# A change to a kernel

A Trainium2 kernel in Tile for eight cores. Each change is traced through the code before it is run; then its result is given, and at the end why.

## The inputs

From the reference program:

~~~python
kernel_name = 'mk_cond_resid_d1_seqx_r2_9e0c90'
_drawn_inputs = setup_float32
def setup_float32(seed: int=0):
    np.random.seed(seed)
    _w = jnp.asarray
    def _rec_inputs():
        import jax
        import jax.numpy as jnp
        _rk = jax.random.key(0)
        x = -0.0003929 + 0.9999 * jax.random.normal(jax.random.fold_in(_rk, 1), (2, 2048, 512), jnp.float32)
        _lenS = 2048 - jax.random.randint(jax.random.fold_in(_rk, 7), (2,), 0, max(1, 2048 // 4) + 1, jnp.int32)
        _lenS2 = 2048 - jax.random.randint(jax.random.fold_in(_rk, 8), (2,), 0, max(1, 2048 // 4) + 1, jnp.int32)
        cond_2048 = 0.00782532 + 1.00527 * jax.random.normal(jax.random.fold_in(_rk, 11), (2, 1024), jnp.float32)
        return (x, cond_2048)
    x, cond_2048 = _rec_inputs()
    def _L0_cond_setup():
        import jax, jax.numpy as jnp
        import numpy as np
        B, S, D_MODEL, D_INNER, D_STATE = (4, 2048, 512, 1024, 16)
        key = jax.random.key(0)
        ks = jax.random.split(key, 12)
        inp = {'x': jax.random.normal(ks[0], (B, S, D_MODEL), jnp.float32), 't_emb': jax.random.normal(ks[1], (B, D_INNER), jnp.float32), 'W_in': jax.random.normal(ks[2], (2 * D_INNER, D_MODEL), jnp.float32) * 0.02, 'W_conv': jax.random.normal(ks[3], (D_INNER, 1, 4), jnp.float32) * 0.1, 'b_conv': jnp.zeros((D_INNER,), jnp.float32), 'ln_g': jnp.ones((D_INNER,), jnp.float32), 'ln_b': jnp.zeros((D_INNER,), jnp.float32), 'W_xproj': jax.random.normal(ks[4], (3 * D_STATE, D_INNER), jnp.float32) * 0.02, 'W_dt': jax.random.normal(ks[5], (D_STATE, D_STATE), jnp.float32) * 0.01, 'b_dt': jax.random.uniform(ks[6], (D_STATE,), jnp.float32) * 0.1, 'A_log': jax.random.normal(ks[7], (D_STATE,), jnp.float32) * 0.1, 'D': jnp.ones((D_INNER,), jnp.float32) * 0.1, 'W_out': jax.random.normal(ks[8], (D_MODEL, D_INNER), jnp.float32) * 0.02}
        return inp
    _L0_cond_all = _L0_cond_setup()
    _L0_cond_in = {k: v for k, v in _L0_cond_all.items() if k in ('W_in', 'W_conv', 'b_conv', 'ln_g', 'ln_b', 'W_xproj', 'W_dt', 'b_dt', 'A_log', 'D', 'W_out')}
    del _L0_cond_all
    return {'x': x, 'cond_2048': cond_2048, 'L0_cond_W_in': _L0_cond_in['W_in'], 'L0_cond_W_conv': _L0_cond_in['W_conv'], 'L0_cond_b_conv': _L0_cond_in['b_conv'], 'L0_cond_ln_g': _L0_cond_in['ln_g'], 'L0_cond_ln_b': _L0_cond_in['ln_b'], 'L0_cond_W_xproj': _L0_cond_in['W_xproj'], 'L0_cond_W_dt': _L0_cond_in['W_dt'], 'L0_cond_b_dt': _L0_cond_in['b_dt'], 'L0_cond_A_log': _L0_cond_in['A_log'], 'L0_cond_D': _L0_cond_in['D'], 'L0_cond_W_out': _L0_cond_in['W_out']}
def setup_float32(seed=0):
    import zlib
    import numpy as np
    out = dict(_drawn_inputs(seed))
    spreads = {'L0_cond_b_conv': (0.0, 0.1),
     'L0_cond_ln_g': (1.0, 0.2),
     'L0_cond_ln_b': (0.0, 0.1),
     'L0_cond_D': (0.10000000149011612, 0.6)}
    factors = {'L0_cond_W_dt': 8.0, 'L0_cond_b_dt': 8.0, 'L0_cond_A_log': 8.0}
    for name, (base, spread) in spreads.items():
        noise = np.random.default_rng([zlib.crc32(name.encode()), seed]).standard_normal(out[name].shape)
        drawn = base * np.exp(spread * noise) if base else spread * noise
        out[name] = jnp.asarray(drawn.astype(out[name].dtype))
    for name, factor in factors.items():
        out[name] = (out[name] * factor).astype(out[name].dtype)
    return out
def setup_inputs():
    return {k: jnp.asarray(v).astype(jnp.bfloat16) for k, v in setup_float32(0).items()}
~~~

## The kernel

This version passes the check below.

~~~python
import concourse.bass as bass
from concourse import mybir
F32 = mybir.dt.float32
F16 = mybir.dt.float16
BF16 = mybir.dt.bfloat16
OP = mybir.AluOpType
AF = mybir.ActivationFunctionType
AX = mybir.AxisListType
S = 2048
DM = 512
CH = 256
NS = 16
TC = 126
T0 = 32
BIG = 60000.0
CHUNKS = [(0, T0)] + [(T0 + TC * i, TC) for i in range(15)] + [(1922, 63), (1985, 63)]
GROUPS = [[0, 1], [2, 3, 4, 5], [6, 7, 8, 9], [10, 11, 12, 13], [14, 15, 16, 17]]
LOCAL_M = 3
BLOCKS = [(0, 512), (512, 512), (1024, 512), (1536, 256), (1792, 128), (1920, 64), (1984, 64)]
DIRECT = (5, 6)
W1 = TC + 1
PH, PL = 4, 2
LAG = {15: (4, 5), 16: (3, 4), 17: (2, 3)}
DPE = 9
def input_shard_spec():
    g = ("core_a", "core_b")
    return {
        "cond_2048": ("hbm", g),
        "L0_cond_W_conv": (g, None, None),
        "L0_cond_b_conv": (g,),
        "L0_cond_ln_g": (g,),
        "L0_cond_ln_b": (g,),
        "L0_cond_D": (g,),
        "L0_cond_W_xproj": (None, g),
    }
def kernel(tc, ins, outs):
    nc = tc.nc
    V, SC, G, PE, SP = nc.vector, nc.scalar, nc.gpsimd, nc.tensor, nc.sync
    out = outs[0]
    x = ins["x"]
    w_in, w_out = ins["L0_cond_W_in"], ins["L0_cond_W_out"]
    pid = nc.partition_id()
    bt = pid % 2
    cg = pid // 2
    import numpy as np
    eye = nc.inline_tensor(np.eye(128, dtype=np.float32), name="eye_c")
    tri = np.zeros((128, 128), np.float16)
    for tau in range(128):
        tri[tau, tau + 1:] = 1.0
    tri_c = nc.inline_tensor(tri, name="tri_c")
    from contextlib import ExitStack
    es = ExitStack()
    with es:
        cp = es.enter_context(tc.tile_pool(name="const", bufs=1))
        wk = es.enter_context(tc.tile_pool(name="work", bufs=2))
        ps = es.enter_context(tc.tile_pool(name="ps", bufs=2, space=bass.MemoryType.PSUM))
        dr = es.enter_context(tc.tile_pool(name="dram", bufs=1, space=bass.MemoryType.DRAM))
        man = tc.manual_schedule(engines={mybir.EngineType.PE, mybir.EngineType.Activation,
                                          mybir.EngineType.DVE, mybir.EngineType.Pool, mybir.EngineType.SP})
        es.enter_context(man)
        xb = x[bass.ds(bt, 1), :, :]
        fr = {}
        def load_x(g):
            cl = GROUPS[g]
            a = CHUNKS[cl[0]][0]
            b = CHUNKS[cl[-1]][0] + CHUNKS[cl[-1]][1]
            w = b - a
            xtok = wk.tile([128, 4, DM], BF16, name="xtok", tag="xt", bufs=3)
            nf = w // 128
            if g == 0:
                for k in range(nf):
                    (SP if k < 2 else SC).dma_start(xtok[:, k, :], xb[0, a + k * 128:a + (k + 1) * 128, :])
                    if k == 0:
                        load_win(0)
            elif nf:
                SP.dma_start(xtok[:, 0:nf, :],
                             xb[:, a:a + nf * 128, :].rearrange("o (n p) d -> p (o n) d", p=128))
            if nf * 128 < w:
                SP.dma_start(xtok[:w - nf * 128, nf, :], xb[0, a + nf * 128:b, :])
            fr[g] = dict(a=a, b=b, w=w, xtok=xtok)
        eye_f = cp.tile([128, 128], F32, name="eye_f")
        SP.dma_start(eye_f[:], eye[:, :])
        warm = cp.tile([128, 1], F32, name="warm")
        V.memset(warm[:], 0.0)
        SC.activation(warm[:], warm[:], AF.Silu)
        win = wk.tile([128, 4, DM], BF16, name="win", tag="xt", bufs=3)
        def load_win(h):
            SP.dma_start(
                win[:, 2 * h:2 * h + 2, :],
                w_in[bass.ds(cg * CH + 1024 * h, CH), :].rearrange("(i p) d -> p i d", p=128))
        load_x(0)
        load_win(1)
        load_x(1)
        def vec(eng, name, src, n=2):
            t = cp.tile([128, n], BF16, name=name + "_b")
            eng.dma_start(t[:], src.rearrange("(i p) -> p i", p=128))
            return t
        wcv_b = cp.tile([128, 2, 4], BF16, name="wcv_b")
        SC.dma_start(wcv_b[:], ins["L0_cond_W_conv"][:, 0, :].rearrange("(i p) k -> p i k", p=128))
        cond_b = vec(SC, "cond", ins["cond_2048"][0, :])
        bconv_b = vec(SC, "bconv", ins["L0_cond_b_conv"][:])
        wx = cp.tile([48, CH], BF16, name="wx")
        SC.dma_start(wx[:], ins["L0_cond_W_xproj"][:, :])
        lg_b = vec(SC, "lg", ins["L0_cond_ln_g"][:])
        lb_b = vec(SP, "lb", ins["L0_cond_ln_b"][:])
        wxd = cp.tile([16, CH], BF16, name="wxd")
        SP.dma_start(wxd[:], ins["L0_cond_W_xproj"][32:48, :])
        wdtT = cp.tile([16, 16], BF16, name="wdtT")
        SP.dma_start(wdtT[:], ins["L0_cond_W_dt"][:, :].rearrange("j k -> k j"))
        bdt_b = cp.tile([128, 16], BF16, name="bdt_b")
        SP.dma_start(bdt_b[:], ins["L0_cond_b_dt"][:].partition_broadcast(128))
        alog = cp.tile([128, 16], BF16, name="alog")
        SP.dma_start(alog[:], ins["L0_cond_A_log"][:].partition_broadcast(128))
        tri_h = cp.tile([128, 128], F16, name="tri_h")
        SP.dma_start(tri_h[:], tri_c[:, :])
        gb_b = cp.tile([128, CH], BF16, name="gb_b")
        dbc = cp.tile([128, CH], BF16, name="dbc")
        dd_b = vec(SP, "dd", ins["L0_cond_D"][:])
        V.memset(gb_b[:], 0.0)
        SP.dma_start(gb_b[0::32, :], ins["L0_cond_ln_g"][:].partition_broadcast(4))
        SP.dma_start(gb_b[1::32, :], ins["L0_cond_ln_b"][:].partition_broadcast(4))
        SP.dma_start(dbc[:], ins["L0_cond_D"][:].partition_broadcast(128))
        eye_b = cp.tile([128, 128], BF16, name="eye_b")
        eye_h = cp.tile([128, 128], F16, name="eye_h")
        ntri = cp.tile([128, 128], F16, name="ntri")
        wcv = cp.tile([128, 2, 4], F32, name="wcv")
        cond = cp.tile([128, 2], F32, name="cond")
        bconv = cp.tile([128, 2], F32, name="bconv")
        lg = cp.tile([128, 2], F32, name="lg")
        lb = cp.tile([128, 2], F32, name="lb")
        lgD = cp.tile([128, 2], F32, name="lgD")
        gbrow = cp.tile([128, 2, CH], F16, name="gbrow")
        an = cp.tile([128, 16], F32, name="an")
        cdiag = cp.tile([128, 2, 4, 128], F16, name="cdiag")
        gdiag = cp.tile([128, 2, 2, 128], F16, name="gdiag")
        winT = cp.tile([128, 4, 4, 128], BF16, name="winT")
        R = cp.tile([128, 2, 56], F16, name="R")
        RK = cp.tile([128, 2, 56], F16, name="RK")
        R2 = cp.tile([128, 2, 2], F16, name="R2")
        ones_h = cp.tile([128, 128], F16, name="ones_h")
        mhalf = cp.tile([128, 4], F32, name="mhalf")
        phalf = cp.tile([128, 4], F32, name="phalf")
        zeros = cp.tile([128, 128], F16, name="zeros")
        xc = cp.tile([128, 2, S], F16, name="xc")
        sg = cp.tile([128, 2, S], F16, name="sg")
        ygt = [cp.tile([128, 1024], F16, name=f"yg{k}") for k in range(3)]
        yg = [ygt[k % 3][:, 0:2 * n].rearrange("p (i t) -> p i t", i=2) for k, (b0, n) in enumerate(BLOCKS)]
        xaug = [cp.tile([128, 512], F16, name=f"xaug{k}") for k in range(6)]
        Mt = [cp.tile([128, NS * W1], F16, name=f"Mt{k}") for k in range(3)]
        ms_t = [cp.tile([128, 4 * W1], F16, name=f"msend{k}") for k in range(2)]
        cols_t = [cp.tile([128, 4, 4, 32], F32, name=f"cols{k}") for k in range(2)]
        q_t = [cp.tile([128, 2, TC + 1], F16, name=f"q{k}") for k in range(2)]
        tot0 = cp.tile([128, 4, 56], F32, name="tot0")
        K1, K2 = tot0[:, 2, :], tot0[:, 3, :]
        send, recv = [], []
        for g, cl in enumerate(GROUPS):
            n = len(cl) + (2 if g == 0 else 0)
            send.append(cp.tile([128, n * 56], F32, name=f"send{g}"))
            if g < 2:
                recv.append(cp.tile([128, 8, n * 56], F32, name=f"recv{g}")[:])
            else:
                recv.append(nc.dram_tensor(f"recv{g}", [128, 8, n * 56], F32)[:, :, :])
        yrecv = [cp.tile([128, 2, 8, n if k in DIRECT else n // 8], F16, name=f"yrecv{k}")
                 for k, (b0, n) in enumerate(BLOCKS)]
        fin = [cp.tile([128, DM], BF16, name=f"fin{k}") for k in range(4)]
        frecv = [nc.dram_tensor(f"frecv{k}", [-(-BLOCKS[k][1] // 128) * 32, 8, DM], BF16) for k in range(DIRECT[0])]
        mrecv = {c: nc.dram_tensor(f"mrecv{c}", [128 if CHUNKS[c][1] == TC else 64, 8, 4 * (CHUNKS[c][1] + 1)], F16)
                 for c in range(LOCAL_M, len(CHUNKS))}
        woutT = cp.tile([128, 8, DM], F16, name="woutT")
        xres = cp.tile([128, len(BLOCKS), DM], BF16, name="xres")
        NG, NB = len(GROUPS), len(BLOCKS)
        cc = es.enter_context(tc.collective(
            replica_groups=[list(range(8))],
            shared_outs=recv + [t[:] for t in yrecv] + [t[:, :, :] for t in frecv]
            + [mrecv[c][:, :, :] for c in mrecv],
            sems=NG + 2 * NB + len(mrecv)))
        sems = list(cc.sems)
        def bcast(dst, src, sem, **kw):
            inc = cc.remote_dma_broadcast_einops(dst, src, remote_sem=sem, **kw)
            cc.wait_inc(sem, inc, acquire=[dst])
        xr0 = wk.tile([128, 2, 512], F16, name="xr", bufs=2)
        G.memset(xr0[:, :, 0:3], 0.0)
        G.memset(send[0][:], 0.0)
        for t in xaug[0:2]:
            G.memset(t[:], 1.0)
        G.memset(zeros[:], 0.0)
        for t in cols_t:
            G.memset(t[:], 0.0)
            G.memset(t[:, 2], 1.0)
        for t in q_t:
            G.memset(t[:, 0, 0:1], BIG)
            G.memset(t[:, 1, 0:1], 0.0)
        for k in range(1, NG):
            G.memset(send[k][:], 0.0)
        for t in xaug[2:]:
            G.memset(t[:], 1.0)
        for t in ms_t:
            G.memset(t[:], 0.0)
        for t in fin[0:2]:
            G.memset(t[:], 0.0)
        V.memset(ones_h[:], 1.0)
        pw = ps.tile([128, 128], F32, name="misc_0", tag="misc", bufs=3)
        for _ in range(18):
            PE.matmul(pw[:], ones_h[:], ones_h[:], start=True, stop=True)
        V.memset(R[:], 0.0)
        V.memset(RK[:], 0.0)
        V.memset(mhalf[:], -0.5)
        V.memset(phalf[:], 0.5)
        V.memset(R[:, :, 48:49], 1.0)
        V.memset(R2[:, :, 0:1], 1.0)
        V.tensor_copy(eye_b[:], eye_f[:])
        V.tensor_copy(eye_h[:], eye_f[:])
        V.tensor_copy(wcv[:], wcv_b[:])
        V.tensor_copy(cond[:], cond_b[:])
        V.tensor_copy(bconv[:], bconv_b[:])
        for i in range(2):
            for k in range(4):
                V.tensor_scalar(cdiag[:, i, k, :], eye_h[:], wcv[:, i, k:k + 1], None, op0=OP.mult)
        def xT_piece(g, n):
            f = fr[g]
            w = f["w"]
            if n == 0:
                f["xT"] = wk.tile([128, 4, 512], BF16, name="xT", bufs=2)
            wn = min(128, w - n * 128)
            pt = ps.tile([128, 4, 128], BF16, name="misc_x", tag="misc", bufs=3)
            for k in range(4):
                PE.transpose(pt[:, k, :wn], f["xtok"][:wn, n, k * 128:(k + 1) * 128], eye_b[:wn, :wn])
            if g == 0 and n == 0:
                V.tensor_copy(f["xT"][:, :, n * 128:n * 128 + wn], pt[:, :, :wn])
            else:
                SC.activation(f["xT"][:, :, n * 128:n * 128 + wn], pt[:, :, :wn], AF.Copy)
        def win_piece(m):
            pt = ps.tile([128, 4, 128], BF16, name="misc_t", tag="misc", bufs=3)
            for k in range(4):
                PE.transpose(pt[:, k, :], win[:, m, k * 128:(k + 1) * 128], eye_b[:])
            if m == 1:
                V.tensor_copy(winT[:, m, :, :], pt[:])
            else:
                SC.activation(winT[:, m, :, :], pt[:], AF.Copy)
        def span(g, h):
            w = fr[g]["w"]
            return (0, w) if h is None else (0, w // 2) if h == 0 else (w // 2, w)
        def proj(g, m, h):
            f = fr[g]
            lo, hi = span(g, h)
            pp = ps.tile([128, 512], F32, name="misc_p", tag="misc", bufs=3)
            for k in range(4):
                PE.matmul(pp[:, :hi - lo], winT[:, m, k, :], f["xT"][:, k, lo:hi], start=k == 0, stop=k == 3)
            return pp, f["a"] + lo, f["a"] + hi
        def xr_piece(g, i, h=None):
            pp, a, b = proj(g, i, h)
            f = fr[g]
            if "xr" not in f:
                f["xr"] = xr0 if g == 0 else wk.tile([128, 2, 512], F16, name="xr", bufs=2)
                if g:
                    p = fr[g - 1]
                    SC.activation(f["xr"][:, :, 0:3], p["xr"][:, :, p["w"]:p["w"] + 3], AF.Copy)
            o = f["xr"][:, i, 3 + a - f["a"]:3 + b - f["a"]]
            if g == 0 and i == 1:
                V.tensor_scalar(o, pp[:, :b - a], cond[:, i:i + 1], None, op0=OP.add)
            else:
                SC.activation(o, pp[:, :b - a], AF.Identity, bias=cond[:, i:i + 1])
        def gate_piece(g, i, h=None):
            pp, a, b = proj(g, 2 + i, h)
            SC.activation(sg[:, i, a:b], pp[:, :b - a], AF.Silu)
        def conv_piece(g, i, h=None):
            f = fr[g]
            lo, hi = span(g, h)
            a, b, w = f["a"] + lo, f["a"] + hi, hi - lo
            pp = ps.tile([128, 512], F32, name="misc_c", tag="misc", bufs=3)
            for k in range(4):
                PE.matmul(pp[:, :w], cdiag[:, i, k, :], f["xr"][:, i, lo + k:hi + k], start=k == 0, stop=k == 3)
            SC.activation(xc[:, i, a:b], pp[:, :w], AF.Silu, bias=bconv[:, i:i + 1])
            if i == 0 and h != 1:
                f["x2"] = wk.tile([128, 2, 512], F16, name="x2", bufs=1)
            if g == 0:
                V.tensor_tensor(f["x2"][:, i, :w], xc[:, i, a:b], xc[:, i, a:b], op=OP.mult)
            elif h == 1:
                SC.activation(f["x2"][:, i, :f["w"]], xc[:, i, f["a"]:f["b"]], AF.Square)
        def stat_piece(g):
            f = fr[g]
            a, x2 = f["a"], f["x2"]
            cl = GROUPS[g]
            nb = len(cl)
            n = nb + (2 if g == 0 else 0)
            pst = ps.tile([128, n, 56], F32, name="misc_s", tag="misc", bufs=3)
            for j, c in enumerate(cl):
                t0, T = CHUNKS[c]
                for i in range(2):
                    PE.matmul(pst[:T, j, 0:51], xc[:, i, t0:t0 + T], R[:, i, 0:51], start=i == 0, stop=i == 1)
                for i in range(2):
                    PE.matmul(pst[:T, j, 51:53], x2[:, i, t0 - a:t0 - a + T], R2[:, i, :], start=i == 0, stop=i == 1)
            sv = send[g][:].rearrange("p (n f) -> p n f", f=56)
            if g == 0:
                for q, W in ((0, R), (1, RK)):
                    for i in range(2):
                        PE.matmul(pst[:, nb + q, :], ones_h[:], W[:, i, :], start=i == 0, stop=i == 1)
                SC.activation(sv[:T0, 0, 0:53], pst[:T0, 0, 0:53], AF.Copy)
                SC.activation(sv[:TC, 1:nb, 0:53], pst[:TC, 1:nb, 0:53], AF.Copy)
                SC.activation(sv[:, nb:, :], pst[:, nb:, :], AF.Copy)
            else:
                k = sum(CHUNKS[c][1] == TC for c in cl)
                if k:
                    SC.activation(sv[:TC, 0:k, 0:53], pst[:TC, 0:k, 0:53], AF.Copy)
                if k < nb:
                    SC.activation(sv[:63, k:, 0:53], pst[:63, k:, 0:53], AF.Copy)
        def front(g):
            if g > 1:
                yield 0
                load_x(g)
                yield 0
                yield 0
                yield 0
            w = fr[g]["w"]
            for n in range((w + 127) // 128):
                yield 512
                xT_piece(g, n)
            for i in range(2):
                for h in range(2):
                    yield 2 * w
                    xr_piece(g, i, h)
            for i in range(2):
                for h in range(2):
                    yield 2 * w
                    conv_piece(g, i, h)
            yield 600
            stat_piece(g)
            yield 0
            yield 0
            bcast(recv[g], send[g][:], sems[g], repeat="R p f -> S p R f")
            yield 0
        def gates(g):
            for i in range(2):
                for h in range(2):
                    yield 2 * sum(CHUNKS[c][1] for c in GROUPS[g])
                    gate_piece(g, i, h)
        grp = {}
        def middle(g):
            yield 0
            cl = GROUPS[g]
            nb = len(cl)
            n = nb + (2 if g == 0 else 0)
            tot = tot0 if g == 0 else wk.tile([128, n, 56], F32, name="tot", bufs=1)
            if g < 2:
                parts = recv[g].rearrange("p (r b) f -> p r b f", b=2)[:, :, bass.ds(bt, 1), :].rearrange("p r b f -> p r (b f)")
            else:
                yield 0
                yield 0
                pt4 = wk.tile([128, 4, n * 56], F32, name="parts", bufs=1)
                SP.dma_start(pt4[:].unsqueeze(2), recv[g].rearrange("p (r b) f -> p r b f", b=2)[:, :, bass.ds(bt, 1), :])
                parts = pt4[:]
                for _ in range(5):
                    yield 0
            V.tensor_reduce(tot[:].rearrange("p n f -> p (n f)"),
                            parts.rearrange("p r f -> p f r"),
                            axis=AX.X, op=OP.add)
            yield 0
            st = wk.tile([128, 8, nb], F32, name="st", tag=f"st{nb}", bufs=2)
            zt = wk.tile([128, nb, 48], F32, name="zt", tag=f"zt{nb}", bufs=1)
            cols = cols_t[g % 2]
            def col(k):
                return st[:, k, :]
            def tot_c(k):
                return tot[:, 0:nb, k]
            def tk(ap):
                return ap.unsqueeze(2).to_broadcast([128, nb, 48])
            def kc(ap):
                return ap.unsqueeze(1).to_broadcast([128, nb, 48])
            nmu = cols[:, 3, 0:nb, 0]
            std = cols[:, 3, 0:nb, 1]
            MU2, VAR, RSTD, Q1, Q2, A0, NRM = range(7)
            V.tensor_scalar(nmu, tot_c(48), -1.0 / 1024, None, op0=OP.mult)
            V.tensor_tensor(col(MU2), nmu, nmu, op=OP.mult)
            V.scalar_tensor_tensor(col(VAR), tot_c(51), 1.0 / 1024, col(MU2), op0=OP.mult, op1=OP.subtract)
            V.tensor_scalar(col(VAR), col(VAR), 0.0, 1e-5, op0=OP.max, op1=OP.add)
            G.tensor_tensor(col(RSTD), col(VAR), mhalf[:, 0:nb], op=OP.pow)
            if g == 0:
                V.tensor_tensor(K2[:, 32:48], K2[:, 32:48], bdt_b[:], op=OP.add)
            V.tensor_tensor(zt[:], tk(nmu), kc(K1[:, 0:48]), op=OP.mult)
            yield 0
            V.tensor_tensor(col(Q1), nmu, tot_c(49), op=OP.mult)
            V.tensor_tensor(zt[:], zt[:], tot[:, 0:nb, 0:48], op=OP.add)
            V.scalar_tensor_tensor(col(Q1), col(Q1), 2.0, tot_c(52), op0=OP.mult, op1=OP.add)
            V.scalar_tensor_tensor(col(Q2), nmu, K1[:, 50:51], tot_c(50), op0=OP.mult, op1=OP.add)
            V.scalar_tensor_tensor(col(Q1), col(MU2), K1[:, 49:50], col(Q1), op0=OP.mult, op1=OP.add)
            yield 0
            if g > 2:
                yield 0
            V.tensor_tensor(zt[:], zt[:], tk(col(RSTD)), op=OP.mult)
            V.tensor_tensor(col(A0), col(Q1), col(RSTD), op=OP.mult)
            V.tensor_tensor(cols[:, 0:3, 0:nb, 0:16], zt[:].rearrange("p n (k s) -> p k n s", s=16),
                            K2[:, 0:48].rearrange("p (k s) -> p k s", s=16).unsqueeze(2)
                            .to_broadcast([128, 3, nb, 16]), op=OP.add)
            V.scalar_tensor_tensor(col(A0), col(Q2), 2.0, col(A0), op0=OP.mult, op1=OP.add)
            yield 0
            th = wk.tile([128, nb, 16], F32, name="th", tag=f"th{nb}", bufs=1)
            SC.activation(th[:], cols[:, 2, 0:nb, 0:16], AF.Tanh)
            V.tensor_tensor(col(A0), col(A0), col(RSTD), op=OP.mult)
            V.tensor_scalar(col(A0), col(A0), K2[:, 48:49], 0.0, op0=OP.add, op1=OP.max)
            V.tensor_scalar(col(A0), col(A0), 1.0, None, op0=OP.min)
            G.tensor_tensor(col(NRM), col(A0), phalf[:, 0:nb], op=OP.pow)
            V.tensor_tensor(std, col(VAR), col(RSTD), op=OP.mult)
            yield 0
            if g > 2:
                yield 0
            ca = cols[:, 2, 0:nb, 0:16]
            cb = cols[:, 0, 0:nb, 0:16]
            V.tensor_tensor(ca, th[:], an[:].unsqueeze(1).to_broadcast([128, nb, 16]), op=OP.mult)
            V.tensor_tensor(cb, cb, col(NRM).unsqueeze(2).to_broadcast([128, nb, 16]), op=OP.mult)
            V.tensor_scalar(ca, ca, 1.0, None, op0=OP.add)
            yield 512
            m = 32 * nb
            pr = ps.tile([128, 4, 128], F32, name="misc_r", tag="misc", bufs=3)
            for k in (2, 0, 1, 3):
                PE.transpose(pr[:m, k, :], cols[:, k, 0:nb, :].rearrange("p n f -> p (n f)"), eye_f[:])
            prs = wk.tile([128, 4, 128], F32, name="prs", bufs=1)
            if g == 0:
                SC.activation(prs[:m, 2], pr[:m, 2], AF.Copy)
                V.tensor_copy(prs[:m, 0:2], pr[:m, 0:2])
            else:
                SC.activation(prs[:m, 0:3], pr[:m, 0:3], AF.Copy)
            ms = wk.tile([128, 128], F16, name="ms", bufs=2)
            SC.activation(ms[:m, 0:TC], pr[:m, 3, 0:TC], AF.Copy)
            pr = prs
            yield 0
            yield 0
            yield 0
            rows = wk.tile([128, 2, 128], F32, name="rows", bufs=2)
            vr = wk.tile([128, 128], F32, name="vr", bufs=1)
            vh = wk.tile([128, 128], F16, name="vh", bufs=2)
            cph = wk.tile([128, 128], F16, name="cph", bufs=2)
            q = q_t[g % 2]
            V.tensor_tensor_scan(rows[:m, 0, 0:TC], pr[:m, 2, 0:TC], zeros[:m, 0:TC], 1.0, op0=OP.mult, op1=OP.add)
            V.reciprocal(rows[:m, 1, 0:TC], rows[:m, 0, 0:TC])
            V.scalar_tensor_tensor(vr[:m, 0:TC], rows[:m, 1, 0:TC], -1.0, pr[:m, 0, 0:TC], op0=OP.mult, op1=OP.mult)
            V.tensor_tensor(cph[:m, 0:TC], rows[:m, 0, 0:TC], pr[:m, 1, 0:TC], op=OP.mult)
            cpd = dr.tile([nb, NS, TC], F16, name=f"cpd{g}")
            yield 0
            pv = ps.tile([128, 4, 32], F32, name="misc_v", tag="misc", bufs=3)
            pvf = pv[:].rearrange("p a b -> p (a b)")
            PE.transpose(pvf[:TC, 0:m], vr[:m, 0:TC], eye_f[:m, :m])
            SC.activation(q[:m, 0, 1:], rows[:m, 1, 0:TC], AF.Copy, scale=-10.0)
            SC.activation(q[:m, 1, 1:], rows[:m, 1, 0:TC], AF.Copy, scale=20.0)
            if g == 0:
                M = view(Mt[0], 0)
                SP.dma_start(M[T0:T0 + 1, :, :], q[0:16, 0, 0:T0 + 1])
                SP.dma_start(M[T0 + 1:T0 + 2, :, :], q[0:16, 1, 0:T0 + 1])
            for j, c in enumerate(cl):
                SP.dma_start(cpd[j, :, :], cph[32 * j:32 * j + 16, 0:TC])
            SC.activation(vh[:m, 0:TC], vr[:m, 0:TC], AF.Copy)
            d = dict(st=st, rows=rows, cph=cph, vh=vh, ms=ms, q=q, cpd=cpd, RSTD=RSTD)
            if cl[0] < LOCAL_M:
                vc = wk.tile([128, 4, 32], F16, name="vc", tag=f"vc{g}", bufs=1)
                SC.activation(vc[:TC, 0:nb, :], pv[:TC, 0:nb, :], AF.Copy)
                d["vc"] = vc
            if cl[-1] >= LOCAL_M:
                v4 = wk.tile([128, 4, 4], F32, name="v4", bufs=2)
                SC.activation(v4[:TC, 0:nb, :], pv[:TC, 0:nb, bass.ds(cg * 4, 4)], AF.Copy)
                d["v4"] = v4
            grp[g] = d
        chunk = {}
        def where(c):
            g = next(k for k, cl in enumerate(GROUPS) if c in cl)
            return g, GROUPS[g].index(c)
        def view(t, c, k=NS):
            T = CHUNKS[c][1]
            return t[:, 0:k * (T + 1)].rearrange("p (s t) -> p s t", s=k)
        def prep_m(c):
            yield 0
            g, j = where(c)
            t0, T = CHUNKS[c]
            d = grp[g]
            if c < LOCAL_M:
                M = view(Mt[c % 3], c)
                for eng, a, b in ((V, 0, 16),) if c == 0 else ((V, 0, 10), (G, 10, 16)):
                    eng.tensor_tensor(M[0:T, a:b, :], tri_h[0:T, 0:T + 1].unsqueeze(1).to_broadcast([T, b - a, T + 1]),
                                      d["vc"][0:T, j, a:b].unsqueeze(2).to_broadcast([T, b - a, T + 1]), op=OP.mult)
                return
            mt = view(ms_t[c % 2], c, 4)
            for s in range(4):
                SC.activation(mt[0:T, s, :], tri_h[0:T, 0:T + 1], AF.Copy, scale=d["v4"][0:T, j, s:s + 1])
                if s % 2:
                    yield 0
            yield 0
            bcast(mrecv[c][:, :, :], ms_t[c % 2][0:128 if T == TC else 64, 0:4 * (T + 1)], sems[NG + 2 * NB + c - LOCAL_M],
                  repeat="R p f -> S p R f")
            yield 0
            yield 0
            yield 0
        def prep(c):
            yield 1024 if c >= DPE else 512
            g, j = where(c)
            t0, T = CHUNKS[c]
            d = grp[g]
            sl = slice(32 * j, 32 * j + 16)
            M = view(Mt[c % 3], c)
            if c:
                SP.dma_start(M[T:T + 1, :, :], d["q"][sl, 0, 0:T + 1])
                SP.dma_start(M[T + 1:T + 2, :, :], d["q"][sl, 1, 0:T + 1])
            if c >= LOCAL_M:
                SP.dma_start(M[0:T, :, :].rearrange("p (r s) t -> p r (s t)", r=4).unsqueeze(2),
                             mrecv[c][0:T, :, :].rearrange("p (r b) f -> p r b f", b=2)[:, :, bass.ds(bt, 1), :])
            H = []
            for i in range(2):
                H.append(view(wk.tile([128, NS * W1], F16, name=f"H{i}", tag="H", bufs=6), c))
                if c == 0:
                    G.memset(H[i][:, :, 0:1], 0.0)
            ce = wk.tile([128, 3, NS], F32, name="cend", bufs=3)
            gs = wk.tile([128, 128], F16, name="gs", bufs=3)
            xa = xaug[0] if c == 0 else (xaug[1 + c % 3] if T == TC else xaug[4 + c % 2])
            chunk[c] = dict(M=M, xa=xa, gs=gs, H=H, T=T, t0=t0, e={}, w={}, ce=ce)
            k = 2 if c >= DPE else 1
            px = ps.tile([128, k, CH], F32, name="misc_n", tag="misc", bufs=3)
            PE.matmul(px[:T].rearrange("p a b -> p (a b)"), d["ms"][32 * j:32 * j + 2, 0:T],
                      gbrow[32 * j:32 * j + 2, 0:k].rearrange("p a b -> p (a b)"), start=True, stop=False)
            for i in range(2):
                PE.matmul(px[:T, :, i * 128:(i + 1) * 128], xc[:, i, t0:t0 + T], gdiag[:, i, 0:k, :],
                          start=False, stop=i == 1)
            SC.activation(xa[0:T, 0:k * CH], px[:T].rearrange("p a b -> p (a b)"), AF.Copy,
                          scale=d["st"][0:T, d["RSTD"], j:j + 1])
            if c < DPE:
                yield 0
                yield 0
                G.tensor_tensor(xa[0:T, CH:2 * CH], xa[0:T, 0:CH], dbc[0:T, :], op=OP.mult)
        def prep_c(c):
            yield 0
            g, j = where(c)
            T = CHUNKS[c][1]
            cpb = wk.tile([128, NS * TC], F16, name="cpb", bufs=3)
            chunk[c]["cpb"] = cpb[:, 0:NS * T].rearrange("p (s t) -> p s t", s=NS)
            SP.dma_start(chunk[c]["cpb"], grp[g]["cpd"][j, :, 0:T].partition_broadcast(128))
        def prep_b(c):
            yield 100
            g, j = where(c)
            t0, T = CHUNKS[c]
            d, k = grp[g], chunk[c]
            sl = slice(32 * j, 32 * j + 16)
            xa, gs, M, ce = k["xa"], k["gs"], k["M"], k["ce"]
            pc = ps.tile([128, 3, NS], F32, name="misc_e", tag="misc", bufs=3)
            for i in range(2):
                PE.matmul(pc[:, i, :], xa[0:T, i * 128:(i + 1) * 128], M[0:T, :, T], start=True, stop=True)
            PE.matmul(pc[:, 2, :], d["rows"][sl, 0, T - 1:T].to_broadcast([16, 128]), eye_f[sl, sl],
                      start=True, stop=True)
            SC.activation(ce[:], pc[:], AF.Copy)
            k["ce_done"] = True
            yield 130
            pg = ps.tile([128, 128], F32, name="misc_a", tag="misc", bufs=3)
            PE.matmul(pg[:T, :T], d["vh"][sl, 0:T], d["cph"][sl, 0:T], start=True, stop=True)
            SC.activation(gs[:T, :T], pg[:T, :T], AF.Copy)
            yield 0
            yield 0
            yield 0
            V.tensor_tensor(gs[:T, :T], gs[:T, :T], ntri[:T, 1:T + 1], op=OP.mult)
        def back_send(k):
            bcast(yrecv[k][:], yg[k], sems[NG + 2 * k], rearrange="R p i (S t) -> S p i R t")
        def back(k):
            b0, n = BLOCKS[k]
            q = n // 8
            if k < 4:
                back_send(k)
            for _ in range(5 if k < 3 else 4 - k):
                yield 0
            yield 1536 if k < 3 else 0
            po = ps.tile([128, 512], F32, name="misc_o", tag="misc", bufs=3)
            o = po[0:2 * q, :]
            for r in range(4):
                for i in range(2):
                    PE.matmul(o, yrecv[k][:, i, 2 * r:2 * r + 2, :].rearrange("p b t -> p (b t)"), woutT[:, 2 * r + i, :],
                              start=r == 0 and i == 0, stop=False)
                    if 2 * r + i in (2, 5):
                        yield 1536 if k < 3 else 0
            PE.matmul(o, eye_b[0:2 * q, 0:2 * q], xres[0:2 * q, k, :], start=False, stop=True)
            SC.activation(fin[k % 2][0:2 * q, :], o, AF.Copy)
            yield 0
            if k < 3:
                yield 0
            bcast(frecv[k][:, :, :], fin[k % 2][0:-(-2 * q // 32) * 32, :], sems[NG + 2 * k + 1], repeat="R p f -> S p R f")
            if k < 3:
                for _ in range(6):
                    yield 0
                for r in range(4):
                    for b in range(2):
                        back_out(k, 4, r, b)
                        yield 0
        def back_out(k, h, r=0, b=None):
            b0, n = BLOCKS[k]
            q, m = n // 8, 8 // h
            for b in range(2) if b is None else (b,):
                SP.dma_start(out[b, b0 + m * r * q:b0 + m * (r + 1) * q, :].rearrange("(r t) f -> t r f", t=q),
                             frecv[k][b * q:(b + 1) * q, m * r:m * (r + 1), :])
        def direct_send(k):
            bcast(yrecv[k][:], yg[k], sems[NG + 2 * k], repeat="R p i t -> S p i R t")
        def direct(k):
            b0, n = BLOCKS[k]
            po = ps.tile([128, 512], F32, name="misc_o", tag="misc", bufs=3)
            PE.matmul(po[:], eye_b[:], xres[:, k, :], start=True, stop=False)
            for r in range(4):
                for i in range(2):
                    PE.matmul(po[:], yrecv[k][:, i, 2 * r:2 * r + 2, :].rearrange("p b t -> p (b t)"),
                              woutT[:, 2 * r + i, :], start=False, stop=r == 3 and i == 1)
            f = fin[k % 2 + 2]
            SC.activation(f[:], po[:], AF.Copy)
            SC.dma_start(out[1, b0:b0 + n, :], f[n:2 * n, :])
            SP.dma_start(out[0, b0:b0 + n, :], f[0:n, :])
        def wout_T():
            yield 0
            for k, (b0, n) in enumerate(BLOCKS):
                q = n if k in DIRECT else n // 8
                for b in range(2):
                    src = x[b, bass.ds(pid * q + b0, q), :] if k not in DIRECT else x[b, b0:b0 + n, :]
                    SP.dma_start(xres[b * q:(b + 1) * q, k, :], src)
                if k % 2:
                    yield 0
            wouts = []
            for r in (0, 4):
                wouts.append(wk.tile([128, 4, 512], BF16, name="wout", tag="xt", bufs=3))
                SP.dma_start(wouts[-1][:], w_out[:, 128 * r:128 * r + 512].rearrange("(n p) c -> p n c", p=128))
                for _ in range(6):
                    yield 0
            for r in range(8):
                wout = wouts[r // 4]
                yield 512
                pt = ps.tile([128, 4, 128], BF16, name="misc_u", tag="misc", bufs=3)
                for k in range(4):
                    PE.transpose(pt[:, k, :], wout[:, k, (r % 4) * 128:(r % 4 + 1) * 128], eye_b[:])
                SC.activation(woutT[:, r, :], pt[:].rearrange("p a b -> p (a b)"), AF.Copy)
        units = []
        first_step = {}
        for c in range(len(CHUNKS)):
            us = 4 if CHUNKS[c][1] == TC else 8
            first_step[c] = len(units)
            for i in range(2):
                for u in range(0, NS, us):
                    units.append((c, i, u, us, u == 0, u + us == NS))
        NU = len(units)
        phs, pls, pys = {}, {}, {}
        def u_ph(n):
            c, i, u, us, first, last = units[n]
            d = chunk[c]
            T = d["T"]
            ph = ps.tile([128, us, T + 1], F32, name="ph", tag="misc", bufs=3)
            PE.matmul(ph[:], d["xa"][0:T + 2, i * 128:(i + 1) * 128], d["M"][0:T + 2, u:u + us, :], start=True, stop=True)
            SC.activation(d["H"][i][:, u:u + us, 1:], ph[:, :, 1:], AF.Copy)
        def u_pl(n):
            c, i, u, us, first, last = units[n]
            d = chunk[c]
            T = d["T"]
            pl = ps.tile([128, us, T + 1], F32, name="pl", tag="pl", bufs=3)
            PE.matmul(pl[:], d["xa"][0:T + 1, i * 128:(i + 1) * 128], d["M"][0:T + 1, u:u + us, :], start=True, stop=True)
            pls[n] = pl
        def u_scan(n):
            c, i, u, us, first, last = units[n]
            d = chunk[c]
            T = d["T"]
            if first:
                d["e"][i] = view(wk.tile([128, NS * W1], F16, name="e", bufs=2), c)
                wt = wk.tile([128, NS * TC], F16, name="w", bufs=3)
                d["w"][i] = wt[:, 0:NS * T].rearrange("p (s t) -> p s t", s=NS)
            e, w = d["e"][i], d["w"][i]
            V.tensor_tensor_scan(
                e[:, u:u + us, :].rearrange("p a b -> p (a b)"),
                pls.pop(n)[:].rearrange("p a b -> p (a b)"),
                d["H"][i][:, u:u + us, :].rearrange("p a b -> p (a b)"),
                0.0, op0=OP.max, op1=OP.min)
        def u_mul(n):
            c, i, u, us, first, last = units[n]
            d = chunk[c]
            T = d["T"]
            e, w = d["e"][i], d["w"][i]
            me = V if n == NU - 1 else G
            me.tensor_tensor(w[:, u:u + us, :], e[:, u:u + us, 1:], d["cpb"][:, u:u + us, :], op=OP.mult)
            if last and c + 1 < len(CHUNKS):
                tmp = wk.tile([128, NS], F32, name="tmp", bufs=2)
                G.tensor_tensor(tmp[:], e[:, :, T], d["ce"][:, i, :], op=OP.subtract)
                G.tensor_tensor(chunk[c + 1]["H"][i][:, :, 0], tmp[:], d["ce"][:, 2, :], op=OP.mult)
        def u_sum(n):
            c, i, u, us, first, last = units[n]
            d = chunk[c]
            T = d["T"]
            if first:
                pys[c, i] = ps.tile([128, 128], F32, name="py", tag="py", bufs=2)
                py = pys[c, i]
                PE.matmul(py[:, :T], d["xa"][0:T, i * 128:(i + 1) * 128], d["gs"][:T, :T], start=True, stop=False)
                PE.matmul(py[:, :T], d["xa"][0:T, CH + i * 128:CH + (i + 1) * 128], eye_h[:T, :T],
                          start=False, stop=False)
            py = pys[c, i]
            for s in range(u, u + us):
                PE.matmul(py[:, :T], eye_h[:], d["w"][i][:, s, :], start=False, stop=s == NS - 1)
        def u_out(n):
            c, i, u, us, first, last = units[n]
            if not last:
                return
            t0, T = CHUNKS[c]
            py = pys.pop((c, i))
            for k, (b0, nn) in enumerate(BLOCKS):
                assert k < 3 or b0 >= t0 + T or backs[k - 3][5] != -1
                lo, hi = max(b0, t0), min(b0 + nn, t0 + T)
                if lo < hi:
                    V.tensor_tensor(yg[k][:, i, lo - b0:hi - b0], py[:, lo - t0:hi - t0],
                                    sg[:, i, lo:hi], op=OP.mult)
        def run(gen):
            for _ in gen:
                pass
        xT_piece(0, 0)
        win_piece(0)
        xT_piece(0, 1)
        win_piece(1)
        xr_piece(0, 0)
        xr_piece(0, 1)
        V.tensor_copy(lg[:], lg_b[:])
        V.tensor_copy(lb[:], lb_b[:])
        for i in range(2):
            pt = ps.tile([128, 48], BF16, name="misc_w", tag="misc", bufs=3)
            PE.transpose(pt[:, :], wx[:, i * 128:(i + 1) * 128], eye_b[:48, :48])
            pd = ps.tile([128, 16], F32, name="misc_d", tag="misc", bufs=3)
            PE.matmul(pd[:], wxd[:, i * 128:(i + 1) * 128], wdtT[:], start=True, stop=True)
            V.tensor_scalar(R[:, i, 0:32], pt[:, 0:32], lg[:, i:i + 1], None, op0=OP.mult)
            V.tensor_scalar(RK[:, i, 0:32], pt[:, 0:32], lb[:, i:i + 1], None, op0=OP.mult)
            V.tensor_scalar(R[:, i, 32:48], pd[:], lg[:, i:i + 1], None, op0=OP.mult)
            V.tensor_scalar(RK[:, i, 32:48], pd[:], lb[:, i:i + 1], None, op0=OP.mult)
        V.tensor_tensor(R[:, :, 49], lg[:], lg[:], op=OP.mult)
        V.tensor_tensor(R[:, :, 50], lg[:], lb[:], op=OP.mult)
        V.tensor_tensor(RK[:, :, 48], lb[:], lb[:], op=OP.mult)
        V.tensor_tensor(R2[:, :, 1], lg[:], lg[:], op=OP.mult)
        conv_piece(0, 0)
        conv_piece(0, 1)
        stat_piece(0)
        bcast(recv[0], send[0][:], sems[0], repeat="R p f -> S p R f")
        SC.activation(an[:], alog[:], AF.Tanh)
        V.tensor_tensor(lgD[:], lg_b[:], dd_b[:], op=OP.mult)
        for i in range(2):
            V.tensor_scalar(gdiag[:, i, 0, :], eye_h[:], lg[:, i:i + 1], None, op0=OP.mult)
            V.tensor_scalar(gdiag[:, i, 1, :], eye_h[:], lgD[:, i:i + 1], None, op0=OP.mult)
        V.tensor_scalar(an[:], an[:], -0.01, None, op0=OP.mult)
        V.tensor_scalar(ntri[:], tri_h[:], -1.0, None, op0=OP.mult)
        V.tensor_copy(gbrow[:, 0, :], gb_b[:])
        V.tensor_tensor(gbrow[:, 1, :], gb_b[:], dbc[:], op=OP.mult)
        f1, m0, f2 = front(1), middle(0), front(2)
        def step(gen, n=1):
            for _ in range(n):
                next(gen, None)
        step(f1, 9)
        win_piece(2)
        win_piece(3)
        step(f2, 2)
        step(m0, 2)
        for _ in range(3):
            step(f1)
            step(m0)
        step(f1)
        step(m0)
        step(f1, 3)
        step(m0)
        step(f2, 3)
        step(m0)
        gate_piece(0, 0)
        gate_piece(0, 1)
        run(f1)
        run(m0)
        run(prep_m(0))
        m1 = middle(1)
        step(m1)
        run(prep(0))
        run(prep_c(0))
        step(m1, 3)
        run(prep_m(1))
        tasks = []
        def at(step, deadline, gen, *after, cost=None):
            nm=gen.__name__+str({k:v for k,v in gen.gi_frame.f_locals.items() if k in('c','g','k') and isinstance(v,int)})
            tasks.append([step, deadline, gen, after, False, next(gen) if cost is None else cost, nm])
            return tasks[-1]
        def advance(t, most):
            if t[4] or not all(a[4] for a in t[3]):
                return
            for _ in range(most):
                c = next(t[2], None)
                if c is None:
                    print('DONE',t[6],'step',cur[0],'dl',t[1],'start',t[0])
                    t[4] = True
                    return
                t[5] = c
        mids, pms, preps = {}, {}, {}
        cur=[-9]
        g0 = {g: first_step[GROUPS[g][0]] for g in range(NG)}
        preps[1] = at(-3, -1, prep(1))
        prepb = {0: at(-2, 1, prep_b(0)), 1: at(1, 4, prep_b(1), preps[1])}
        prepc = {1: at(-2, 0, prep_c(1), preps[1])}
        mids[1] = at(-2, -20, m1, cost=0)
        pms[2] = at(-2, -8, prep_m(2), mids[1])
        gts = {0: None, 1: at(8, 20, gates(1))}
        wout_task = at(58, 88, wout_T())
        for g in range(2, NG):
            if g == 2:
                f = at(-4, -1, f2, cost=512)
            else:
                late = 8 if g == 4 else 0
                f = at(max(0, g0[g] - 72) + late, g0[g] - 46 + late, front(g), gts[g - 2])
            mids[g] = at(g0[g] - 50, g0[g] - 28, middle(g), f)
            gts[g] = at(g0[g] - (46 if g < 3 else 24), g0[g] - (12 if g < 3 else 0), gates(g), f)
        for c in range(2, len(CHUNKS)):
            g = where(c)[0]
            if c > 2:
                pms[c] = at(max(-2, first_step[c] - 28), first_step[c] - 16, prep_m(c), mids[g], pms[c - 1])
            preps[c] = at(first_step[c] - (16 if c < 17 else 12), first_step[c] - 4, prep(c), pms[c])
            prepc[c] = at(first_step[c] - 8, first_step[c] - 2, prep_c(c), preps[c])
            prepb[c] = at(first_step[c] - 7, first_step[c] + 1, prep_b(c), preps[c])
        sent = 0
        backs = []
        bucket = 0
        def finish(t):
            for a in t[3]:
                finish(a)
            advance(t, 1000)
        def ensure(n):
            c = units[n][0]
            if c in preps:
                finish(preps[c])
        sum_at, out_at = {}, {}
        for m in range(NU):
            ls, lo = LAG.get(units[m][0], (4, 6))
            sum_at.setdefault(m + ls, []).append(m)
            out_at.setdefault(m + lo, []).append(m)
        for n in range(-PH, max(out_at) + 1):
            cur[0]=n
            if 0 <= n + PL < NU:
                u_pl(n + PL)
            if 0 <= n < NU:
                if units[n][1] == 0 and units[n][4] and units[n][0] in prepc:
                    finish(prepc[units[n][0]])
                while units[n][5] and "ce_done" not in chunk[units[n][0]]:
                    for a in prepb[units[n][0]][3]:
                        finish(a)
                    advance(prepb[units[n][0]], 1)
                u_scan(n)
            if n + PH < NU:
                ensure(min(n + PH + 2, NU - 1))
                u_ph(n + PH)
            for m in out_at.get(n, ()):
                if units[m][0] > 1:
                    advance(gts[where(units[m][0])[0]], 1000)
                u_out(m)
                c, i, u, us, first, last = units[m]
                if last and i == 1:
                    while sent < NB and BLOCKS[sent][0] + BLOCKS[sent][1] <= CHUNKS[c][0] + CHUNKS[c][1]:
                        if sent in DIRECT:
                            direct_send(sent)
                        elif sent == 4:
                            back_send(sent)
                            at(n + 1, n + 1, back(sent), wout_task)
                        else:
                            backs.append(at(n + 1, n + (12 if sent < 3 else 2), back(sent), wout_task, cost=-1))
                        sent += 1
            if 0 <= n < NU:
                u_mul(n)
            for m in sum_at.get(n, ()):
                finish(prepb[units[m][0]])
                u_sum(m)
            bucket = min(bucket + 1000, 1800)
            for t in sorted(tasks, key=lambda t: t[1]):
                for _ in range(2):
                    if t[0] <= n and not t[4] and t[5] <= max(0, bucket + 300):
                        lag = t[5] <= 0
                        bucket -= max(t[5], 0)
                        advance(t, 1)
                        if lag:
                            break
        for t in tasks:
            advance(t, 1000)
        yw = cp.tile([1, 8], F16, name="yw")
        SP.dma_start(yw[:], yrecv[DIRECT[-1]][0:1, 0, :, 0])
        back_out(3, 1)
        for k in DIRECT:
            direct(k)
            if k == DIRECT[0]:
                back_out(4, 1)
~~~

## The check

Each version is built for the chip and then run in the instruction-level simulator with its race detector on. The run must end, and the outputs must be finite and agree with the reference within bounds. A version can fail by a data race, a semaphore race, a deadlock, NaN or inf, wrong values, a read of memory that it has not written, or a refusal by the build. The simulator fills memory that was never written with NaN and refuses most reads of bytes that still belong to an earlier tile. Tile gives a tile its slot at its first write; tiles of one tag take their slots in the order in which the code first writes them, while other ready work may be reordered; a deadlock over slots is found when the kernel is built. The race detector takes semaphore waits and drains, with what follows from them, as order. Queue order serves between TensorE's matmuls and transposes, except in the row-tile case below; on another engine it does not order a compute instruction's write after an earlier compute instruction's read, whatever the distance. It also counts as data races, when nothing orders them, two engines on one PSUM bank and 32-partition quadrant, reads included; two matmuls from different row tiles of one tiling mode into one bank and quadrant; and two Pool instructions in which different Q7 cores both read or both write the same 16 partitions, the cores being counted from each operand's start partition. A wait on an engine's compute instruction covers its earlier compute instructions. Most reads of SBUF or PSUM bytes last written under another tensor's name are refused, padding included.

## Change 1, to the kernel above

~~~diff
--- before.py
+++ after.py
@@ -11,12 +11,12 @@
 CH = 256
 NS = 16
 TC = 126
-T0 = 32
+T0 = 63
 BIG = 60000.0
-CHUNKS = [(0, T0)] + [(T0 + TC * i, TC) for i in range(15)] + [(1922, 63), (1985, 63)]
+CHUNKS = [(0, T0)] + [(T0 + TC * i, TC) for i in range(15)] + [(1953, 63), (2016, 32)]
 GROUPS = [[0, 1], [2, 3, 4, 5], [6, 7, 8, 9], [10, 11, 12, 13], [14, 15, 16, 17]]
 LOCAL_M = 3
-BLOCKS = [(0, 512), (512, 512), (1024, 512), (1536, 256), (1792, 128), (1920, 64), (1984, 64)]
+BLOCKS = [(0, 512), (512, 512), (1024, 512), (1536, 288), (1824, 128), (1952, 64), (2016, 32)]
 DIRECT = (5, 6)
 W1 = TC + 1
 PH, PL = 4, 2
@@ -164,7 +164,7 @@
                  for k, (b0, n) in enumerate(BLOCKS)]
         fin = [cp.tile([128, DM], BF16, name=f"fin{k}") for k in range(4)]
         frecv = [nc.dram_tensor(f"frecv{k}", [-(-BLOCKS[k][1] // 128) * 32, 8, DM], BF16) for k in range(DIRECT[0])]
-        mrecv = {c: nc.dram_tensor(f"mrecv{c}", [128 if CHUNKS[c][1] == TC else 64, 8, 4 * (CHUNKS[c][1] + 1)], F16)
+        mrecv = {c: nc.dram_tensor(f"mrecv{c}", [-(-CHUNKS[c][1] // 32) * 32, 8, 4 * (CHUNKS[c][1] + 1)], F16)
                  for c in range(LOCAL_M, len(CHUNKS))}
         woutT = cp.tile([128, 8, DM], F16, name="woutT")
         xres = cp.tile([128, len(BLOCKS), DM], BF16, name="xres")
@@ -302,8 +302,9 @@
                 k = sum(CHUNKS[c][1] == TC for c in cl)
                 if k:
                     SC.activation(sv[:TC, 0:k, 0:53], pst[:TC, 0:k, 0:53], AF.Copy)
-                if k < nb:
-                    SC.activation(sv[:63, k:, 0:53], pst[:63, k:, 0:53], AF.Copy)
+                for j in range(k, nb):
+                    T = CHUNKS[cl[j]][1]
+                    SC.activation(sv[:T, j, 0:53], pst[:T, j, 0:53], AF.Copy)
         def front(g):
             if g > 1:
                 yield 0
@@ -482,7 +483,7 @@
                 if s % 2:
                     yield 0
             yield 0
-            bcast(mrecv[c][:, :, :], ms_t[c % 2][0:128 if T == TC else 64, 0:4 * (T + 1)], sems[NG + 2 * NB + c - LOCAL_M],
+            bcast(mrecv[c][:, :, :], ms_t[c % 2][0:-(-T // 32) * 32, 0:4 * (T + 1)], sems[NG + 2 * NB + c - LOCAL_M],
                   repeat="R p f -> S p R f")
             yield 0
             yield 0
@@ -572,9 +573,12 @@
             PE.matmul(o, eye_b[0:2 * q, 0:2 * q], xres[0:2 * q, k, :], start=False, stop=True)
             SC.activation(fin[k % 2][0:2 * q, :], o, AF.Copy)
             yield 0
-            if k < 3:
+            if k != 3:
                 yield 0
             bcast(frecv[k][:, :, :], fin[k % 2][0:-(-2 * q // 32) * 32, :], sems[NG + 2 * k + 1], repeat="R p f -> S p R f")
+            if k == 3:
+                yield 0
+                back_out(k, 1)
             if k < 3:
                 for _ in range(6):
                     yield 0
@@ -593,13 +597,14 @@
         def direct(k):
             b0, n = BLOCKS[k]
             po = ps.tile([128, 512], F32, name="misc_o", tag="misc", bufs=3)
-            PE.matmul(po[:], eye_b[:], xres[:, k, :], start=True, stop=False)
+            m = 2 * n
+            PE.matmul(po[:m], eye_b[:m, :m], xres[:m, k, :], start=True, stop=False)
             for r in range(4):
                 for i in range(2):
-                    PE.matmul(po[:], yrecv[k][:, i, 2 * r:2 * r + 2, :].rearrange("p b t -> p (b t)"),
+                    PE.matmul(po[:m], yrecv[k][:, i, 2 * r:2 * r + 2, :].rearrange("p b t -> p (b t)"),
                               woutT[:, 2 * r + i, :], start=False, stop=r == 3 and i == 1)
             f = fin[k % 2 + 2]
-            SC.activation(f[:], po[:], AF.Copy)
+            SC.activation(f[:m], po[:m], AF.Copy)
             SC.dma_start(out[1, b0:b0 + n, :], f[n:2 * n, :])
             SP.dma_start(out[0, b0:b0 + n, :], f[0:n, :])
         def wout_T():
@@ -866,9 +871,6 @@
                             break
         for t in tasks:
             advance(t, 1000)
-        yw = cp.tile([1, 8], F16, name="yw")
-        SP.dma_start(yw[:], yrecv[DIRECT[-1]][0:1, 0, :, 0])
-        back_out(3, 1)
         for k in DIRECT:
             direct(k)
             if k == DIRECT[0]:
~~~

### Trace

1. The hunks, in order.
 - Constants: `T0` 32→63, the last chunks become (1953, 63) and (2016, 32), and the last blocks become 288, 128, 64 and 32 wide.
 - `mrecv`: row count is now T rounded up to 32.
 - `stat_piece`: one ScalarE copy per short chunk.
 - `prep_m`: source rows of the broadcast from `ms_t`.
 - `back`: an extra yield for block 4, and `back_out(3, 1)` moves inside.
 - `direct`: cut to `m = 2 * n` rows of `po`, `eye_b`, `xres` and `fin`.
 - Tail: the `yw` tile with its DMA, and the late `back_out(3, 1)`, go away.

2. Coverage. Chunk c from 1 to 16 begins at 63+126(c−1). Chunk 1 is 63..189, chunk 8 is 945..1071, chunk 15 is 1827..1953, then 1953..2016 and 2016..2048. Blocks run 1536..1824, 1824..1952, 1952..2016 and 2016..2048. No token is skipped or repeated. Group widths are 189, 504, 504, 504 and 347, all at most 512.

3. Loading and fronts. Group 0 has w=189, so nf=1, `load_win(0)` is issued at k=0, and the remaining 61 rows go to `xtok[:61, 1, :]`. `xT_piece(0, 1)` uses wn=61, so only loaded rows are transposed. Group 4 has the odd width 347, and its halves are 0..173 and 173..347. Do odd F16 starts break an operand rule? The Trainium skill's SBUF page asks for element-size alignment only, and PSUM outputs here start at column 0 in fp32. That closes.

4. Chunk 0 at T=63. Its units take us=8, so `ph` is 8·64=512 fp32, exactly one 2 KiB bank. `xa` is `xaug[0]`, set whole to 1.0, and `prep` writes rows 0..62, leaving rows 63 and 64 at 1.0 for the K=65 operand. `M[T0:T0 + 1]` and the next row come by DMA, so partition 63 as a start is no engine operand. Token rows beyond 63 in `send[0]` come from `G.memset(send[0][:], 0.0)`. Nothing is unwritten.

5. Chunk 17 at T=32, storage. `mrecv[17]` is [32, 8, 132]; the source is `ms_t[1][0:32, 0:132]`, zeroed at the start and rewritten in rows 0..31. `prep` reads `mrecv[c][0:32]`, all of it broadcast. `xaug[5]` serves chunk 17 alone, so rows 32 and 33 hold 1.0. `u_ph` holds 8·33=264 fp32. In `stat_piece`, j=2 copies 63 rows and j=3 copies 32, each matching what the matmuls wrote into `pst[:T, j]`. Both are ScalarE reads after the matmuls finish. Storage holds.

6. Chunk 17, matmul geometry. The contraction length is now 32 where it was 63. In `prep_b(17)`, `where(17)` gives g=4, j=3, so `sl` is 96..112. The lines are `PE.matmul(pc[:, i, :], xa[0:T, i * 128:(i + 1) * 128], M[0:T, :, T], start=True, stop=True)` for i=0, 1, then `PE.matmul(pc[:, 2, :], d["rows"][sl, 0, T - 1:T].to_broadcast([16, 128]), eye_f[sl, sl], ...)`.
 The first two have K=32 on partitions 0..31: a 32-row tile at row 0, 128 columns wide. The third has K=16 on partitions 96..111: a 32-row tile at row 96, also 128 columns wide. All three write the tile `pc`, which is 48 fp32 per partition, one bank, in all four quadrants.
 Is there an order between them? They follow each other on TensorE with no other engine's instruction, wait or yield between. The first wait is in `SC.activation(ce[:], pc[:], AF.Copy)`, after all three. Tile leaves two TensorE writers of one tile to queue order, which does not serve across row tiles. The Trainium skill's PSUM page says different row tiles of one tiling mode cannot access one bank at once, and that software must keep them apart.

7. Was this pairing there before? Before, the T=32 chunk was c=0 with j=0: both operands began at partition 0, the same row tile. Chunk 17 then had K=63, a 64-row mode against the 32-row mode of `rows[sl]`. In the new version c=0 has K=63 with j=0, and c=16 has K=63 with j=2, again 64 against 32. Full chunks have K=126, a 128-row mode. Only c=17 now joins one tiling mode with rows 0 and 96.

8. Does the line run for c=17? `prepb[c]` is made for every c in `range(2, len(CHUNKS))`, and `while units[n][5] and "ce_done" not in chunk[units[n][0]]` forces the pc part at the last unit of each half. It runs on every core.

9. Other matmuls of chunk 17. `px` mixes K=2 at row 96 with K=128 `xc`, so the modes differ. `pg` is a single matmul with K=16. `py` has K=32 at row 0 twice, then K=128 with `eye_h`. `u_ph` and `u_pl` have K=34 and 33 at row 0. None of these repeats the clash.

10. Block 3. n=288 gives q=36 and 2q=72. `frecv[3]` has 3·32=96 rows and the source is `fin[1][0:96]`; rows 72..95 are left from the memset or block 1's write under the same tile, so they are written. `xres` takes rows 0..35 and 36..71 by DMA, and `eye_b[0:72, 0:72]` matches. `back_out(3, 1)` reads rows b·36 to (b+1)·36 after the broadcast's `cc.wait_inc`, and its consumer stays behind that acquire. The `ygt` reuse assertion asks that `backs[0]` has begun before chunk 13 writes block 3, which begins in the same chunk as before.

11. `direct` and the tail. For k=5, m=128; for k=6, m=64. `po[:64]`, `eye_b[:64, :64]`, `xres[:64, 6, :]` and `f[:64]` agree, and the output DMAs read rows 0..31 and 32..63. The first matmul has K=64 at row 0, the rest K=128. The removed `yw` DMA waited for `yrecv[6]`, but `direct` reads `yrecv[k]` behind its own acquire, so no data wait is lost.

12. Weighing. Shapes, coverage and writers hold, and the moved output keeps its wait. The remaining fault is certain on every schedule: in `prep_b(17)` the matmuls from row tile 0 and row tile 96 of the 32-row mode write one PSUM bank with nothing between them. The race detector is expected to report that as a data race.

Verdict before the run: it fails with a data race (chance of passing: 6 in 100).

### Result

The version failed with a data race.

~~~text
concourse.bass_interp.WorkerRaceCondition: Worker process crashed during simulation: 1 (exit code 1), 2 (exit code 1), 3 (exit code 1), 4 (exit code 1), 5 (exit code 1), 6 (exit code 1), 7 (exit code 1), 8 (exit code 1)
Worker 1 raised bass_rust.PsumBankConflict: PSUM bank conflict (core 0): PE WRITE(misc_e_3485) and the earlier PE WRITE(misc_e_3485) both use PSUM bank 1, partitions 0-31, and nothing orders them: the earlier instruction is PE instruction #2770 and engine PE is only synchronized with PE instructions through #2730. PSUM collision: two Tensor Engine matmuls from different row tiles (stationary operands at SBUF partitions 0 and 96, tiling mode 32x128) write the same PSUM bank quadrant (partitions 0-127 and 0-127) without ordering. The PE array runs different row tiles of one tiling mode concurren [cut]
Prior Instruction I-3487 :  PE Matmult out=[dt.float32@misc_e_3485_set+16:[[48, 128], [1, 16]]] in=[dt.float16@Mt2_192_set+32:[[2032, 32], [33, 16]], dt.float16@xaug5_189_set+128:[[512, 32], [1, 128]]] start_tensor_calc=True stop_tensor_calc=True tile_size=(32, 128) tile_position=(0, 0) ldweights=False  layer=timed_kernel
Current Instruction I-3488 :  PE Matmult out=[dt.float32@misc_e_3485_set+32:[[48, 128], [1, 16]]] in=[dt.float32@eye_f_114_set+12384:[[128, 16], [1, 16]], dt.float32@rows_2563_set+24607:[[256, 16], [0, 128]]] start_tensor_calc=True stop_tensor_calc=True tile_size=(32, 128) tile_position=(96, 0)  update:S[PE_88]+=7 layer=timed_kernel
Prior Instruction Traceback:
File "kernel.py", line 869, in kernel
advance(t, 1)
File "kernel.py", line 781, in advance
c = next(t[2], None)
File "kernel.py", line 542, in prep_b
PE.matmul(pc[:, i, :], xa[0:T, i * 128:(i + 1) * 128], M[0:T, :, T], start=True, stop=True)
~~~

## Trying a fix

Steps 6 to 8 found it: I-3487 and I-3488 are `misc_e_3485` matmuls at rows 0 and 96, mode 32x128; the message is cut at "concurren". A repair can separate their modes. Spanning all `32 * nb` written `rows` does so without another PSUM slot.

~~~diff
--- before.py
+++ after.py
@@ -541,5 +541,6 @@
             for i in range(2):
                 PE.matmul(pc[:, i, :], xa[0:T, i * 128:(i + 1) * 128], M[0:T, :, T], start=True, stop=True)
-            PE.matmul(pc[:, 2, :], d["rows"][sl, 0, T - 1:T].to_broadcast([16, 128]), eye_f[sl, sl],
+            m = 32 * len(GROUPS[g])
+            PE.matmul(pc[:, 2, :], d["rows"][0:m, 0, T - 1:T].to_broadcast([m, 128]), eye_f[0:m, sl],
                       start=True, stop=True)
             SC.activation(ce[:], pc[:], AF.Copy)
~~~

For chunk 17 the third matmul has K=128 beside K=32, two modes, as in `px`; group 0 gets K=64 at row 0 beside K=63 or K=126. The identity columns still select the sixteen wanted rows. The others are multiplied by zero and must be finite: the scan wrote them, with padding factors 1.0 or within 0.01 of it. The main risk is a tail fault hidden by this early stop, such as the 96-row broadcast or the moved output. Chance of passing: 83 in 100.

The patched version passed the check.

The run confirms that widening the third `pc` matmul clears the report, and no later fault appeared; the patched version was not run on a chip. It cures the fault: in chunk 17 the third matmul now starts at row 0 like the other two, and it no longer shares their tiling mode. It makes the other rows' finiteness a condition. A separate PSUM tile for `pc[:, 2, :]` should also cure it, since two live tiles never share a bank, but that was not run. No run tested the change's other hunks alone.

## Why change 1 failed

The rule comes from the message and from the Trainium skill's PSUM page: matmuls from different row tiles of one tiling mode may not write one bank and quadrant unordered. Before the change these lines were protected by row 0 for both operands in chunk 0 and by a 64-row mode in chunk 17. A chip would be harmed too where the two overlap: the page measured error 1004 at four or more columns, and each matmul here writes 16.

The trace in hindsight. Step 6 decided it, and steps 7 and 8 correctly added why only chunk 17 clashes and that the line is forced.

Step 10 is false at "before chunk 13 writes block 3". Chunk 12 spans 63+126·11=1449 to 1575 and already contains 1536; chunk 13 begins at 1575. The old chunk 12, 1418 to 1544, also reached 1536, so its remark about the same chunk as before holds.

The patched version, which keeps the block 3 and tail edits, agrees with steps 10 and 11 on shapes and waits, though no run tested those edits alone. No run showed a second fault.

To carry over. When a change alters a chunk's length or its group position, recompute the row tile and tiling mode of every matmul that writes the same PSUM bank and quadrant. A contraction cut to 32 rows or fewer shares the 32-row mode with a 16-row slice when both tiles are equally wide in columns, and in one PSUM bank and quadrant the two then clash unless they have the same row tile or something orders them.
